# Softmax normalisation and the attention output split in a fused MLA and MoE layer: probability scaling, PSUM evacuation and their semaphores

A Trainium2 kernel in raw Bass, reviewed for correctness before it was run.

## The reference

~~~python
import numpy as np
import jax
import jax.numpy as jnp
def _softmax(x, axis=-1):
    return jax.nn.softmax(x, axis=axis)
def _gelu(x):
    return jax.nn.gelu(x, approximate=True)
def _silu(x):
    return jax.nn.silu(x)
def _sigmoid(x):
    return jax.nn.sigmoid(x)
def _layernorm(x, axis=-1, eps=1e-05):
    m = jnp.mean(x, axis=axis, keepdims=True)
    v = jnp.var(x, axis=axis, keepdims=True)
    return (x - m) / jnp.sqrt(v + eps)
def _scatter_add(tgt, idx, src, axis=0):
    return tgt.at[idx].add(src)
def _segment_sum(src, seg, n):
    return jax.ops.segment_sum(src, seg, n)
kernel_name = 'mk_seq_preln_d1_jaxref_r8_d210f3'
def setup_inputs(seed: int=0):
    np.random.seed(seed)
    _w = jnp.asarray
    def _L0_attn_setup():
        import jax, jax.numpy as jnp
        import numpy as np
        B, S, HID = (2, 256, 256)
        NH, DN, DR, DV, RANK = (16, 128, 64, 128, 64)
        DQK = DN + DR
        SCALE = DQK ** (-0.5)
        EPS = 1e-05
        def _rope(x, theta):
            x1, x2 = (x[..., 0::2], x[..., 1::2])
            c, s = (jnp.cos(theta), jnp.sin(theta))
            return jnp.stack([x1 * c - x2 * s, x1 * s + x2 * c], axis=-1).reshape(x.shape)
        def _layernorm(x, gamma, beta):
            mu = jnp.mean(x, axis=-1, keepdims=True)
            var = jnp.var(x, axis=-1, keepdims=True)
            return (x - mu) * jax.lax.rsqrt(var + EPS) * gamma + beta
        key = jax.random.key(seed)
        ks = jax.random.split(key, 8)
        def xavier(k, fan_in, fan_out, gain=1.0):
            lim = gain * np.sqrt(6.0 / (fan_in + fan_out))
            return jax.random.uniform(k, (fan_in, fan_out), jnp.float32, -lim, lim)
        return {'hidden_states': jax.random.normal(ks[0], (B, S, HID), jnp.float32), 'freqs_cis': jax.random.uniform(ks[1], (S, DR // 2), jnp.float32) * 2.0 * np.pi, 'Wq': xavier(ks[2], HID, NH * DQK), 'Wkv_a': xavier(ks[3], HID, RANK + DR), 'kv_gamma': jnp.ones((RANK,), jnp.float32), 'kv_beta': jnp.zeros((RANK,), jnp.float32), 'Wkv_b': xavier(ks[4], RANK, NH * (DN + DV)), 'Wout': xavier(ks[5], NH * DV, HID, gain=1.0 / np.sqrt(2.0))}
    _L0_attn_in = _L0_attn_setup()
    def _L0_ffn_setup():
        import jax, jax.numpy as jnp
        import numpy as np
        B, S, D = (4, 64, 256)
        E, K, H = (8, 2, 176)
        HS = 2 * 176
        ALPHA = 0.001
        W_SCALE = 0.02
        def _moe_forward(hidden_states, gate_w, w_gate, w_up, w_down, sw_gate, sw_up, sw_down):
            b, s, d = hidden_states.shape
            x = hidden_states.reshape(-1, d)
            T = x.shape[0]
            logits = x @ gate_w
            scores = jax.nn.softmax(logits, axis=-1)
            topk_w, topk_idx = jax.lax.top_k(scores, K)
            mask = jax.nn.one_hot(topk_idx, E, dtype=scores.dtype).sum(axis=1)
            ce = mask.mean(axis=0)
            Pi = scores.mean(axis=0)
            aux_loss = (Pi * ce * E).sum() * ALPHA
            comb = jnp.zeros((T, E), dtype=x.dtype)
            comb = comb.at[jnp.arange(T)[:, None], topk_idx].add(topk_w)
            g = jax.nn.silu(jnp.einsum('td,edh->teh', x, w_gate)) * jnp.einsum('td,edh->teh', x, w_up)
            routed = jnp.einsum('teh,ehd,te->td', g, w_down, comb)
            shared = jax.nn.silu(x @ sw_gate) * (x @ sw_up) @ sw_down
            out = (routed + shared).reshape(b, s, d)
            return (out, aux_loss)
        key = jax.random.key(seed)
        ks = jax.random.split(key, 8)
        rn = lambda k, sh: jax.random.normal(k, sh, dtype=jnp.float32)
        return {'hidden_states': rn(ks[0], (B, S, D)), 'gate_w': rn(ks[1], (D, E)) * W_SCALE, 'w_gate': rn(ks[2], (E, D, H)) * W_SCALE, 'w_up': rn(ks[3], (E, D, H)) * W_SCALE, 'w_down': rn(ks[4], (E, H, D)) * W_SCALE, 'sw_gate': rn(ks[5], (D, HS)) * W_SCALE, 'sw_up': rn(ks[6], (D, HS)) * W_SCALE, 'sw_down': rn(ks[7], (HS, D)) * W_SCALE}
    _L0_ffn_in = _L0_ffn_setup()
    _d = {'L0_attn_hidden_states': _L0_attn_in['hidden_states'], 'L0_attn_freqs_cis': _L0_attn_in['freqs_cis'], 'L0_attn_Wq': _L0_attn_in['Wq'], 'L0_attn_Wkv_a': _L0_attn_in['Wkv_a'], 'L0_attn_kv_gamma': _L0_attn_in['kv_gamma'], 'L0_attn_kv_beta': _L0_attn_in['kv_beta'], 'L0_attn_Wkv_b': _L0_attn_in['Wkv_b'], 'L0_attn_Wout': _L0_attn_in['Wout'], 'L0_ffn_gate_w': _L0_ffn_in['gate_w'], 'L0_ffn_w_gate': _L0_ffn_in['w_gate'], 'L0_ffn_w_up': _L0_ffn_in['w_up'], 'L0_ffn_w_down': _L0_ffn_in['w_down'], 'L0_ffn_sw_gate': _L0_ffn_in['sw_gate'], 'L0_ffn_sw_up': _L0_ffn_in['sw_up'], 'L0_ffn_sw_down': _L0_ffn_in['sw_down']}
    _x0 = _d['L0_attn_hidden_states']
    _d['L0_attn_hidden_states'] = jax.random.normal(jax.random.fold_in(jax.random.key(seed), 1), (8, 256, 256), dtype=_x0.dtype)
    del _x0
    return _d
def reference(L0_attn_hidden_states, L0_attn_freqs_cis, L0_attn_Wq, L0_attn_Wkv_a, L0_attn_kv_gamma, L0_attn_kv_beta, L0_attn_Wkv_b, L0_attn_Wout, L0_ffn_gate_w, L0_ffn_w_gate, L0_ffn_w_up, L0_ffn_w_down, L0_ffn_sw_gate, L0_ffn_sw_up, L0_ffn_sw_down):
    def _L0_attn_ref(hidden_states, freqs_cis, Wq, Wkv_a, kv_gamma, kv_beta, Wkv_b, Wout):
        import jax, jax.numpy as jnp
        import numpy as np
        B, S, HID = (2, 256, 256)
        NH, DN, DR, DV, RANK = (16, 128, 64, 128, 64)
        DQK = DN + DR
        SCALE = DQK ** (-0.5)
        EPS = 1e-05
        def _rope(x, theta):
            x1, x2 = (x[..., 0::2], x[..., 1::2])
            c, s = (jnp.cos(theta), jnp.sin(theta))
            return jnp.stack([x1 * c - x2 * s, x1 * s + x2 * c], axis=-1).reshape(x.shape)
        def _layernorm(x, gamma, beta):
            mu = jnp.mean(x, axis=-1, keepdims=True)
            var = jnp.var(x, axis=-1, keepdims=True)
            return (x - mu) * jax.lax.rsqrt(var + EPS) * gamma + beta
        b, s, _ = hidden_states.shape
        max_len = freqs_cis.shape[0]
        pos = jnp.arange(s) % max_len
        theta = freqs_cis[pos]
        q = (hidden_states @ Wq).reshape(b, s, NH, DQK)
        q_nope, q_rope = (q[..., :DN], q[..., DN:])
        q_rope = _rope(q_rope, theta[None, :, None, :])
        kv = hidden_states @ Wkv_a
        kv_c, k_rope = (kv[..., :RANK], kv[..., RANK:])
        k_rope = _rope(k_rope, theta[None, :, :])
        kv_c = _layernorm(kv_c, kv_gamma, kv_beta)
        kvb = (kv_c @ Wkv_b).reshape(b, s, NH, DN + DV)
        k_nope, v = (kvb[..., :DN], kvb[..., DN:])
        k = jnp.concatenate([k_nope, jnp.broadcast_to(k_rope[:, :, None, :], (b, s, NH, DR))], axis=-1)
        q = jnp.concatenate([q_nope, q_rope], axis=-1)
        scores = jnp.einsum('bthd,bshd->btsh', q, k) * SCALE
        weights = jax.nn.softmax(scores.astype(jnp.float32), axis=2).astype(q.dtype)
        attn = jnp.einsum('btsh,bshd->bthd', weights, v).reshape(b, s, NH * DV)
        return attn @ Wout
    def _L0_ffn_ref(hidden_states, gate_w, w_gate, w_up, w_down, sw_gate, sw_up, sw_down):
        import jax, jax.numpy as jnp
        import numpy as np
        B, S, D = (4, 64, 256)
        E, K, H = (8, 2, 176)
        HS = 2 * 176
        ALPHA = 0.001
        W_SCALE = 0.02
        def _moe_forward(hidden_states, gate_w, w_gate, w_up, w_down, sw_gate, sw_up, sw_down):
            b, s, d = hidden_states.shape
            x = hidden_states.reshape(-1, d)
            T = x.shape[0]
            logits = x @ gate_w
            scores = jax.nn.softmax(logits, axis=-1)
            topk_w, topk_idx = jax.lax.top_k(scores, K)
            mask = jax.nn.one_hot(topk_idx, E, dtype=scores.dtype).sum(axis=1)
            ce = mask.mean(axis=0)
            Pi = scores.mean(axis=0)
            aux_loss = (Pi * ce * E).sum() * ALPHA
            comb = jnp.zeros((T, E), dtype=x.dtype)
            comb = comb.at[jnp.arange(T)[:, None], topk_idx].add(topk_w)
            g = jax.nn.silu(jnp.einsum('td,edh->teh', x, w_gate)) * jnp.einsum('td,edh->teh', x, w_up)
            routed = jnp.einsum('teh,ehd,te->td', g, w_down, comb)
            shared = jax.nn.silu(x @ sw_gate) * (x @ sw_up) @ sw_down
            out = (routed + shared).reshape(b, s, d)
            return (out, aux_loss)
        out, _aux = _moe_forward(hidden_states, gate_w, w_gate, w_up, w_down, sw_gate, sw_up, sw_down)
        return out
    x = L0_attn_hidden_states
    x = x + _L0_attn_ref(_layernorm(x, axis=-1), L0_attn_freqs_cis, L0_attn_Wq, L0_attn_Wkv_a, L0_attn_kv_gamma, L0_attn_kv_beta, L0_attn_Wkv_b, L0_attn_Wout)
    x = x + _L0_ffn_ref(_layernorm(x, axis=-1), L0_ffn_gate_w, L0_ffn_w_gate, L0_ffn_w_up, L0_ffn_w_down, L0_ffn_sw_gate, L0_ffn_sw_up, L0_ffn_sw_down)
    return x
_drawn_inputs = setup_inputs
def setup_inputs(seed=0):
    import zlib
    import numpy as np
    out = dict(_drawn_inputs(seed))
    spreads = {'L0_attn_kv_gamma': (1.0, 0.6), 'L0_attn_kv_beta': (0.0, 0.415)}
    factors = {'L0_attn_freqs_cis': 8.0,
     'L0_attn_Wq': 8.0,
     'L0_attn_Wkv_a': 4.793,
     'L0_ffn_gate_w': 8.0,
     'L0_ffn_w_gate': 8.0,
     'L0_ffn_w_up': 8.0,
     'L0_ffn_w_down': 8.0,
     'L0_ffn_sw_gate': 2.881,
     'L0_ffn_sw_up': 2.851,
     'L0_ffn_sw_down': 2.845}
    for name, (base, spread) in spreads.items():
        noise = np.random.default_rng([zlib.crc32(name.encode()), seed]).standard_normal(out[name].shape)
        drawn = base * np.exp(spread * noise) if base else spread * noise
        out[name] = jnp.asarray(drawn.astype(out[name].dtype))
    for name, factor in factors.items():
        out[name] = (out[name] * factor).astype(out[name].dtype)
    return out
~~~

## The kernel before

This version passed the check below.

Parts that the change does not touch are left out, as marked.

~~~python
from contextlib import ExitStack
import concourse.bass as bass
from concourse import mybir
F32 = mybir.dt.float32
F32R = mybir.dt.float32r
I32 = mybir.dt.int32
ALU = mybir.AluOpType
ACT = mybir.ActivationFunctionType
AX = mybir.AxisListType
P = 128
B, S, D = 8, 256, 256
NT = S // P
KD = D // P
NH, DN, DR, DV, RANK = 16, 128, 64, 128, 64
DQK = DN + DR
NP = NH // 2
HR = DR // 2
PAIRS = B * NP
HEADS = B * NH
E, H = 8, 176
HS = 2 * H
ES = -(-HS // P)
HALF = E // 2
HK = 88
HC = H // HK
TOP = 2
SCALE = float(DQK) ** -0.5
EPS = 1e-5
GROUP = 2
RING = 5
TW = 2 * P + 3 * RANK
ROOM = B * S
TILES = TOP * B * S // P + E - 1
ROWS = E * ROOM + P
WIDE = D + 2
TOKENS = B * S
FIRST = 4
def chunk_rows(m):
    return min(P, HS - m * P)
def flat2(t):
    return t[:, :, :].rearrange("p a b -> p (a b)")
def tile(j):
    return slice(j * P, (j + 1) * P)
class Events:
    def __init__(self, nc, ctx):
        def sem(name):
            return ctx.enter_context(nc.semaphore(name))
        self.in_loaded = [sem(f"in_loaded{b}") for b in range(B)]
        self.xf_stored = sem("xf_stored")
        self.scattered = [sem(f"scattered{n}") for n in range(2)]
        self.out_stored = sem("out_stored")
        self.q_full, self.qraw_done, self.qcos_done, self.qrot_part, self.qrot_done, self.qhi_done, self.qlo_done = map(
            sem, ("q_full", "qraw_done", "qcos_done", "qrot_part", "qrot_done", "qhi_done", "qlo_done"))
        self.small_inv, self.rinv_done, self.norm_full, self.norm_done, self.on_done, self.ohi_done, self.olo_done, self.out_done = map(
            sem, ("small_inv", "rinv_done", "norm_full", "norm_done", "on_done", "ohi_done", "olo_done", "out_done"))
        self.s_full, self.max_done, self.exp_done = map(sem, ("s_full", "max_done", "exp_done"))
        self.t_full, self.phi_done, self.plo_done, self.pv_done = map(sem, ("t_full", "phi_done", "plo_done", "pv_done"))
        self.vara_done, self.rsa_part, self.rsa_done, self.xha_done, self.xa_turned, self.xahi_done, self.xalo_done = map(
            sem, ("vara_done", "rsa_part", "rsa_done", "xha_done", "xa_turned", "xahi_done", "xalo_done"))
        self.kv_full, self.vark_done, self.rsk_part, self.rsk_done, self.kr_done, self.kn_done, self.kp_part, self.kp_done = map(
            sem, ("kv_full", "vark_done", "rsk_part", "rsk_done", "kr_done", "kn_done", "kp_part", "kp_done"))
        self.k_turned, self.khi_done, self.klo_done, self.kvhi_done, self.kvlo_done = map(
            sem, ("k_turned", "khi_done", "klo_done", "kvhi_done", "kvlo_done"))
        self.x2_done, self.varf_done, self.rsf_part, self.rsf_done, self.xhf_done, self.xf_turned, self.xfhi_done, self.xflo_done = map(
# ... lines 65 to 83 left out
PARTS = 3 + 4 * KD
DOWNS = E // 2
class Layer:
    def __init__(self, nc, ctx):
        def sb(name, shape, dt=F32):
            return ctx.enter_context(nc.sbuf_tensor(name, shape, dt))
        def bank(name):
            return ctx.enter_context(nc.psum_tensor(name, [P, 2, S], F32))
# ... lines 92 to 94 left out
        with ExitStack() as early:
            self.wq_hi, self.wq_lo = (early.enter_context(nc.sbuf_tensor(f"wq_{x}", [P, KD, NH, P], F32R)) for x in ("hi", "lo"))
        with ExitStack() as early:
            early.enter_context(nc.sbuf_tensor("md_gap", down, F32R))
            self.md_raw = early.enter_context(nc.sbuf_tensor("md_raw", down, F32))
# ... lines 100 to 103 left out
        with ExitStack() as early:
            def ring(name, shape, count):
                return [early.enter_context(nc.sbuf_tensor(f"{name}{n}", shape, F32)) for n in range(count)]
# ... lines 107 to 111 left out
        with ExitStack() as loaded:
            self.mgu_raw, self.sgu_raw, self.sd_raw = (
                loaded.enter_context(nc.sbuf_tensor(f"{name}_raw", shape, F32)) for name, shape in shapes.items())
# ... lines 115 to 199 left out
def prepare_act(nc, L, act):
# ... lines 201 to 209 left out
    def prep_x(b):
        act.wait_ge(ev.xa_turned, b + 1)
        if b >= 2:
            act.wait_ge(ev.q_full, NP * (b - 1))
        copy(L.xa_hi[b % 2], L.xa_spot(b)[:, :, :]).then_inc(ev.xahi_done, 1)
    def prep_k(b):
        act.wait_ge(ev.k_turned, b + 1)
        if b >= 2:
            act.wait_ge(ev.s_full, NH * (b - 1))
        copy(L.kT_hi[b % 2][:, :], L.k_spot(b)).then_inc(ev.khi_done, 1)
    return prep_normal, prep_x, prep_k
def chains(nc, L, dve):
    vec, bn = nc.vector, L.bn
    def minus_hi(lo, src, hi):
        return vec.tensor_tensor(lo, src, hi.bitcast(F32), ALU.subtract)
    def step(ins, carry=False):
# ... lines 226 to 230 left out
    def moments(src, mean, var, done):
# ... lines 232 to 237 left out
        vec.tensor_scalar(mean[:, :, 0], mean[:, :, 0], -1.0, None, ALU.mult)
        vec.tensor_scalar(var[:, :], mean[:, :, 1], EPS, None, ALU.add).then_inc(done, 1)
    return step, moments, minus_hi
def prepare_dve(nc, L, dve):
# ... lines 242 to 249 left out
    def prep_x(b):
        dve.wait_ge(ev.xahi_done, b + 1)
        minus_hi(L.xa_lo[b % 2], L.xa_spot(b)[:, :, :], L.xa_hi[b % 2]).then_inc(ev.xalo_done, 1)
    def prep_kv(b):
        dve.wait_ge(ev.kv_full, b + 1)
# ... lines 255 to 275 left out
    def prep_k(b):
        dve.wait_ge(ev.khi_done, b + 1)
        minus_hi(L.kT_lo[b % 2][:, :], L.k_spot(b), L.kT_hi[b % 2][:, :]).then_inc(ev.klo_done, 1)
    return prep_moments, prep_x, prep_kv, prep_rot, prep_kn, prep_k
def rounding(nc, L):
# ... lines 281 to 379 left out
ROPE_STEPS = KD
HEAD_LOADS = 16 * (KD + 2)
# ... lines 382 to 388 left out
def front_sp(nc, L, F, d, sp):
# ... lines 390 to 392 left out
    def load_heads(g):
# ... lines 394 to 398 left out
        for k in range(KD):
            sp.dma_start(L.wq_raw[g % RING][:, k, :, :],
                         d["Wq"].rearrange("(k p) (h n) -> p k h n", p=P, h=NH)[:, k, heads, :]).then_inc(F.heads_in[g], 16)
        if g >= 1:
            load_wout(F, sp, d, g)
# ... lines 404 to 450 left out
def front_pe(nc, L, F, pe, beside):
# ... lines 452 to 475 left out
    def multiply(h):
        pe.wait_ge(F.w_evac, h + 1)
        if h >= 2:
            pe.wait_ge(F.wlo_done, h - 1)
        to, t = flat2(F.made[h % 2]), F.turned[h % 2]
        for k in range(KD):
# ... lines 482 to 491 left out
def front_dve(nc, L, F, dve, beside, clear):
# ... lines 493 to 520 left out
    step(vec.scalar_tensor_tensor(an, tu, -(two_pi - first - second), an, ALU.mult, ALU.add))
    vec.tensor_scalar(an, an, 3.1415925, -3.1415925, ALU.min, ALU.max).then_inc(F.angle_done, 1)
    dve.wait_ge(F.angle_done, 1)
    step(vec.scalar_tensor_tensor(tu, an, -1.0, an, ALU.mult, ALU.min))
    vec.tensor_scalar(tu, tu, two_pi / 4, None, ALU.add).then_inc(F.cos_angle, 1)
    clear()
    dve.wait_ge(F.const_step, 8)
# ... lines 528 to 539 left out
    def trig():
# ... lines 541 to 543 left out
        vec.tensor_scalar(L.qsin[even, :], L.ps_m[even, 0, :], -SCALE, None, ALU.mult)
        vec.tensor_scalar(L.qsin[odd, :], L.ps_m[odd, 0, :], SCALE, None, ALU.mult).then_inc(F.trig_set, 1)
        vec.tensor_copy(L.kcos[:, :, :], F.cos4[:, :, 0, :])
        vec.tensor_copy(L.ksin[:, :, :], F.sin4[:, :, 0, :])
    trig()
    for h in range(NH):
# ... lines 550 to 554 left out
        vec.tensor_tensor(L.wo_lo[rows, h // 2, :], prod[rows, KD * RANK:KD * RANK + D],
                          L.wo_hi[rows, h // 2, :].bitcast(F32), ALU.subtract).then_inc(F.wlo_done, 1)
        if h % GROUP == GROUP - 1:
            g = h // GROUP
            dve.wait_ge(F.rope_hi, ROPE_STEPS * (g + 1))
            for k in range(KD):
                hi, lo, src = rope_of(L, g, k)
                vec.tensor_tensor(lo, src, hi.bitcast(F32), ALU.subtract).then_inc(F.rope_lo, 1)
        if h == 0:
            small()
        beside(h)
def front_pool(nc, L, F, pool, beside):
    gp, ev = nc.gpsimd, L.events
    gp.memset(L.ident[:, :], 0.0).then_inc(F.ident_step, 1)
    pool.wait_ge(F.ident_step, 1)
    gp.affine_select(out=L.ident[:, :], in_=L.ident[:, :], compare_op=ALU.not_equal, fill=1.0, base=0,
                     pattern=[[-1, P]], channel_multiplier=1).then_inc(F.ident_step, 1)
    gp.memset(L.one[:, :], 1.0).then_inc(ev.ones_set, 1)
    gp.memset(L.ones[:, :].bitcast(F32), 1.0).then_inc(ev.ones_set, 1)
    gp.memset(F.before_f[:, :], 1.0).then_inc(F.const_step, 1)
    at = 0
    for count, stride, base, down in ((E, ROOM, 0, 0), (ROOM // P, P, 0, 0), (TILES, 1, 0, 0), (1, 1, 0, 1), (TILES, P, TOP * TOKENS, 1),
                                      (NT, P, 0, 1)):
        gp.iota(F.counts_i[:, at:at + count], [[stride, count]], base=base, channel_multiplier=down).then_inc(F.const_step, 1)
        at += count
    pool.wait_ge(F.const_step, 7)
# ... lines 581 to 585 left out
    for g in range(NH // GROUP):
        pool.wait_ge(F.heads_in[g], HEAD_LOADS)
        for k in range(KD):
            hi, _, src = rope_of(L, g, k)
            gp.tensor_copy(hi, src).then_inc(F.rope_hi, 1)
        beside(g)
def loop(nc, L, d):
    ev = L.events
    with ExitStack() as ctx:
        def sb(name, shape, dt=F32):
            return ctx.enter_context(nc.sbuf_tensor(name, shape, dt))
        xs = nc.dram_tensor("routed_in", (ROWS, WIDE), F32, kind="Internal").ap()
        ys = nc.dram_tensor("routed_out", (TOP * TOKENS + TILES * P, D), F32, kind="Internal").ap()
        xfs = nc.dram_tensor("normal_turned", (B, P, 2 * KD * S), F32, kind="Internal").ap()
# ... lines 600 to 619 left out
        with ExitStack() as attending:
            def at(name, shape, dt=F32):
                return attending.enter_context(nc.sbuf_tensor(name, shape, dt))
            qswap = [at(f"qswap{n}", [P, 2, S]) for n in range(2)]
            qf = [at(f"qf{n}", [P, 2, S]) for n in range(2)]
            q_hi, q_lo = ([at(f"q_{x}{n}", [P, 2, S], F32R) for n in range(2)] for x in ("hi", "lo"))
            probs = [at(f"probs{n}", [P, NT, S]) for n in range(3)]
            with ExitStack() as early:
                F = Front(nc, L, lambda name, shape, dt=F32: early.enter_context(nc.sbuf_tensor(name, shape, dt)),
                          lambda name: ctx.enter_context(nc.semaphore(name)))
            pT_hi, pT_lo = ([at(f"pT_{x}{n}", [P, NT, S], F32R) for n in range(3)] for x in ("hi", "lo"))
            rinv_1 = [at(f"rinv_1{n}", [P, NT, 2]) for n in range(2)]
            rinv = [at(f"rinv{n}", [P, NT, 2, RANK]) for n in range(2)]
            norm = at("norm", [P, S])
            on = [at(f"on{n}", [P, S]) for n in range(2)]
            o_hi, o_lo = ([at(f"o_{x}{n}", [P, S], F32R) for n in range(2)] for x in ("hi", "lo"))
        gate, unit = ([sb(f"{name}{n}", [P, S]) for n in range(2)] for name in ("gate", "unit"))
        u_hi, u_lo = ([sb(f"u_{x}{n}", [P, S], F32R) for n in range(3)] for x in ("hi", "lo"))
        act_g, u_g = ([sb(f"{name}{n}", [P, H]) for n in range(2)] for name in ("act_g", "u_g"))
        xg = [sb(f"xg{n}", [P, WIDE]) for n in range(4)]
        xt_hi, xt_lo = ([sb(f"xt_{x}{n}", [P, KD, P], F32R) for n in range(3)] for x in ("hi", "lo"))
        ut_hi, ut_lo = ([sb(f"ut_{x}{n}", [P, HC, P], F32R) for n in range(2)] for x in ("hi", "lo"))
        yb = [sb(f"yb{n}", [P, D]) for n in range(3)]
        passed, part = (sb(name, [P, TILES, E]) for name in ("passed", "part"))
# ... lines 644 to 672 left out
        def batch(b):
            return 0 <= b < B
        def pair(g):
            return 0 <= g < PAIRS
        block = ctx.enter_context(nc.Block())
        @block.sync
        def _(sp):
# ... lines 680 to 683 left out
            def load_turned(b):
                if b < 2:
                    sp.wait_ge(ev.q_full, PAIRS - NP * (1 - b))
                elif b < 6:
                    sp.wait_ge(ev.out_done, PAIRS)
                else:
                    sp.wait_ge(ev.gu_full, ES * (b - 5))
# ... lines 691 to 704 left out
            def clear():
                sp.wait_ge(ev.zeros_set, 3)
                sp.dma_start(xs[:, :].rearrange("(e n) m -> n e m", n=P)[:, 0:E * ROOM // P + 1:ROOM // P, :],
                             xhat_g[:, 0:1, :].to_broadcast([P, E + 1, WIDE])).then_inc(ev.cleared, 16)
            def gather(b):
                sp.dma_start(got[b][:, :, :, :].rearrange("p k j m -> p (k j) m"),
# ... lines 711 to 741 left out
        def _(pe):
            prep_turn, prep_kv, prep_k = prepare_pe(nc, L, pe)
            def query(g):
# ... lines 745 to 747 left out
                if i == 0:
                    pe.wait_ge(F.wlo_done, 2 * p + 2)
                    pe.wait_ge(F.rope_lo, ROPE_STEPS * (p + 1))
                if g >= 1:
# ... lines 752 to 758 left out
            def scores(h):
# ... lines 760 to 762 left out
                if g % NP == 0 and n == 0:
                    pe.wait_ge(ev.klo_done, i + 1)
                if h >= 2:
                    pe.wait_ge(ev.exp_done, h - 1)
                for j in range(NT):
                    last = three(L.ps_s[h % 2][:, j, :],
                                 [(q_hi[g % 2][:, n, tile(j)], q_lo[g % 2][:, n, tile(j)], L.kT_hi[i % 2][:, :], L.kT_lo[i % 2][:, :])])
                last.then_inc(ev.s_full, 1)
            def turn(h):
                pe.wait_ge(ev.exp_done, h + 1)
                if h >= 2:
                    pe.wait_ge(ev.plo_done, h - 1)
                for c in range(NT):
                    for j in range(NT):
                        last = nc.tensor.transpose(turned[h % 2][:, c, tile(j)], probs[h % 3][:, j, tile(c)], L.ident[:, :])
                last.then_inc(ev.t_full, 1)
            def attend(h):
                g, n = divmod(h, 2)
                i = g // NP
                pe.wait_ge(ev.plo_done, h + 1)
                if n == 0:
                    pe.wait_ge(ev.norm_done, g + 1)
                if n == 0 and g % NP == 0:
                    pe.wait_ge(ev.kvlo_done, i + 1)
                hi, lo = L.kv_hi[i % 2], L.kv_lo[i % 2]
                wide = "p n c -> p (n c)"
                last = three(L.ps_o[:, 0, :],
                             [(hi[:, c, half[n], :].rearrange(wide), lo[:, c, half[n], :].rearrange(wide),
                               pT_hi[h % 3][:, c, :], pT_lo[h % 3][:, c, :]) for c in range(NT)], start=n == 0, stop=n == 1, skip=True)
                last.then_inc(ev.pv_done, 1)
            def norms(g):
                if g == 0:
                    pe.wait_ge(F.wlo_done, NH)
                pe.wait_ge(ev.rinv_done, g + 1)
                if g >= 1:
                    pe.wait_ge(ev.on_done, g)
                for j in range(NT):
                    last = nc.tensor.transpose(L.ps_o[:, 1, tile(j)], rinv[g % 2][:, j, :, :].rearrange("p n c -> p (n c)"), L.ident[:, :])
                last.then_inc(ev.norm_full, 1)
            def project(g):
                i, p = divmod(g, NP)
                pe.wait_ge(ev.olo_done, g + 1)
                if p == 0 and i >= 1:
                    pe.wait_ge(ev.x2_done, i)
                for j in range(NT):
                    last = three(L.ps_y[:, j, :], [(o_hi[g % 2][:, tile(j)], o_lo[g % 2][:, tile(j)], L.wo_hi[:, p, :], L.wo_lo[:, p, :])],
                                 start=p == 0 and j == 0, stop=p == NP - 1, skip=True)
                last.then_inc(ev.out_done, 1)
            def turn_f(b):
                pe.wait_ge(ev.xhf_done, b + 1)
# ... lines 813 to 832 left out
            def gate_up(b, m):
# ... lines 834 to 836 left out
                if n == 0:
                    pe.wait_ge(ev.qcos_done, PAIRS)
                    pe.wait_ge(ev.part_lo, splits_upto(L, 2))
                elif n == 1:
                    pe.wait_ge(ev.exp_done, HEADS)
                elif n >= 3:
                    pe.wait_ge(ev.unit_done, n - 2)
# ... lines 844 to 850 left out
            def down(b, m):
                n = ES * b + m
                pe.wait_ge(ev.ulo_done, n + 1)
                if n == 0:
                    pe.wait_ge(ev.exp_done, HEADS)
                if m == 0 and b >= 2:
                    pe.wait_ge(ev.acc_done, b - 1)
# ... lines 858 to 911 left out
            for g in range(PAIRS):
# ... lines 913 to 922 left out
                    prep_kv(i + 1)
                if r == 5 and batch(i + 1):
                    prep_k(i + 1)
                if routed(i, r) == 6 and batch(i - 1):
                    turn_f(i - 1)
                if routed(i, r) == 7 and batch(i - 1):
                    logits(i - 1)
                if pair(g + 4):
                    query(g + 4)
                if pair(g - 1):
                    norms(g - 1)
                if pair(g + 1):
                    scores(2 * (g + 1) + 1)
                if pair(g - 3):
                    project(g - 3)
                turn(2 * g)
                if pair(g - 1):
                    attend(2 * (g - 1))
                    attend(2 * (g - 1) + 1)
            turn(HEADS - 1)
            gate_up(0, 0)
            project(PAIRS - 3)
            norms(PAIRS - 1)
            attend(HEADS - 2)
            attend(HEADS - 1)
            project(PAIRS - 2)
            gate_up(0, 1)
            gate_up(0, 2)
            project(PAIRS - 1)
            rank(B - 2)
            gate_up(1, 0)
            down(0, 0)
# ... lines 955 to 1000 left out
        def _(act):
# ... lines 1002 to 1004 left out
            def swap(g):
# ... lines 1006 to 1008 left out
                copy(qswap[g % 2][even, :, :], L.ps_q[odd, :, :])
                copy(qswap[g % 2][odd, :, :], L.ps_q[even, :, :]).then_inc(ev.qraw_done, 1)
            def query_hi(g):
                act.wait_ge(ev.qrot_done, g + 1)
                if g >= 2:
                    act.wait_ge(ev.s_full, 2 * g - 2)
                copy(q_hi[g % 2][:, :, :], qf[g % 2][:, :, :]).then_inc(ev.qhi_done, 1)
            def exps(h):
                act.wait_ge(ev.max_done, h + 1)
                if h >= 3:
                    act.wait_ge(ev.t_full, h - 2)
                for j in range(NT):
                    last = nc.scalar.activation(probs[h % 3][:, j, :], L.ps_s[h % 2][:, j, :], ACT.Exp,
                                                bias=nmax[:, h % NH, j:j + 1], accum_out=rsum[:, h % NH, j:j + 1])
                last.then_inc(ev.exp_done, 1)
            def probs_hi(h):
                act.wait_ge(ev.t_full, h + 1)
                if h >= 3:
                    act.wait_ge(ev.pv_done, h - 2)
                copy(pT_hi[h % 3][:, :, :], turned[h % 2][:, :, :]).then_inc(ev.phi_done, 1)
            def norm_out(g):
                act.wait_ge(ev.norm_full, g + 1)
                if g >= 1:
                    act.wait_ge(ev.on_done, g)
                copy(norm[:, :], L.ps_o[:, 1, :]).then_inc(ev.norm_done, 1)
            def attended_hi(g):
                act.wait_ge(ev.on_done, g + 1)
                if g >= 2:
                    act.wait_ge(ev.out_done, g - 1)
                copy(o_hi[g % 2][:, :], on[g % 2][:, :]).then_inc(ev.ohi_done, 1)
            def normal_f(b):
                act.wait_ge(ev.rsf_done, b + 1)
                if b == 1:
                    act.wait_ge(ev.cleared, 16)
                if b >= 2:
                    act.wait_ge(ev.scattered[b % 2], 64 * (b // 2))
                    act.wait_ge(ev.xf_turned, b - 1)
                for j in range(NT):
                    last = nc.scalar.activation(xhat_of[b][:, j, 0:D], L.x2[:, b, j, :], ACT.Identity, scale=rstd_f[:, j:j + 1], bias=off_f[:, j:j + 1])
                last.then_inc(ev.xhf_done, 1)
            def turned_hi(b):
                act.wait_ge(ev.xf_turned, b + 1)
                if b >= 1:
                    act.wait_ge(ev.xf_stored, 16 * b)
                    act.wait_ge(ev.logits_full, b)
                copy(xf_hi, misc[:, :, :]).then_inc(ev.xfhi_done, 1)
            def gate_exp(b):
                act.wait_ge(ev.lmax_done, b + 1)
# ... lines 1057 to 1067 left out
            def unit_hi(b, m):
# ... lines 1069 to 1071 left out
                if n >= 3:
                    act.wait_ge(ev.down_done, n - 2)
                copy(u_hi[n % 3][0:rows, :], unit[n % 2][0:rows, :]).then_inc(ev.uhi_done, 1)
            def rows_hi(j):
                act.wait_ge(ev.xt_full, j + 1)
                if j >= 3:
                    act.wait_ge(ev.g_full, j - 2)
                copy(xt_hi[j % 3][:, :, :].rearrange("p k n -> p (k n)"), ps_x[j % 2][:, 0, :]).then_inc(ev.xthi_done, 1)
            def rows_act(j):
                act.wait_ge(ev.g_full, j + 1)
# ... lines 1082 to 1084 left out
            def units_hi(j):
                act.wait_ge(ev.ut_full, j + 1)
                if j >= 2:
                    act.wait_ge(ev.y_full, j - 1)
                copy(ut_hi[j % 2][0:HK, :, :].rearrange("p c n -> p (c n)"), ps_u[j % 2][0:HK, 0, :]).then_inc(ev.uthi_done, 1)
            def rows_out(j):
                act.wait_ge(ev.y_full, j + 1)
                if j >= 3:
                    act.wait_ge(ev.y_stored[j % 3], 16 * (j // 3))
                copy(yb[j % 3][:, :], ps_e[j % 2][:, 0, :]).then_inc(ev.y_done, 1)
            def beside(h):
                if h == 2:
# ... lines 1097 to 1110 left out
            for g in range(PAIRS):
                i, r = divmod(g, NP)
                exps(2 * g + 1)
                if pair(g + 2):
                    query_hi(g + 2)
                if pair(g - 1):
                    probs_hi(2 * (g - 1) + 1)
                if pair(g - 2):
                    attended_hi(g - 2)
                if pair(g + 1):
                    exps(2 * (g + 1))
                if pair(g - 1):
                    norm_out(g - 1)
                if r == 4 and batch(i - 1):
                    normal_f(i - 1)
                if r == 0 and i >= 1 and batch(i + 1):
                    prep_normal(i + 1)
                if g in part_round:
                    split_hi(part_round[g])
                if r == 2 and batch(i + 1):
                    prep_x(i + 1)
                if r == 5 and batch(i + 1):
                    prep_k(i + 1)
                if routed(i, r) == 6 and batch(i - 1):
                    turned_hi(i - 1)
                if routed(i, r) == 7 and batch(i - 1):
                    gate_exp(i - 1)
                if pair(g + 4):
                    swap(g + 4)
                probs_hi(2 * g)
            probs_hi(HEADS - 1)
            attended_hi(PAIRS - 2)
            norm_out(PAIRS - 1)
            silu(0, 0)
            attended_hi(PAIRS - 1)
            unit_hi(0, 0)
            silu(0, 1)
            unit_hi(0, 1)
            split_hi(PARTS + 3)
            silu(0, 2)
            normal_f(B - 1)
            unit_hi(0, 2)
# ... lines 1153 to 1180 left out
        def _(dve):
# ... lines 1182 to 1189 left out
                vec.tensor_tensor(qf[g % 2][:, :, :], L.ps_q[:, :, :], L.qcos[:, :].unsqueeze(1).to_broadcast([P, 2, S]),
                                  ALU.mult).then_inc(ev.qcos_done, 1)
            def maxima(h):
                dve.wait_ge(ev.s_full, h + 1)
                vec.tensor_reduce(nmax[:, h % NH, :], L.ps_s[h % 2][:, :, :], AX.X, ALU.max, negate=True).then_inc(ev.max_done, 1)
            def inverse(g):
                p = g % NP
                dve.wait_ge(ev.exp_done, 2 * g + 2)
                if g >= 2:
                    dve.wait_ge(ev.rinv_done, g - 1)
                vec.reciprocal(rinv_1[g % 2][:, :, :], rsum[:, 2 * p:2 * p + 2, :].rearrange("p n j -> p j n")).then_inc(ev.small_inv, 1)
            def spread(g):
                dve.wait_ge(ev.small_inv, g + 1)
                if g >= 2:
                    dve.wait_ge(ev.norm_full, g - 1)
                vec.tensor_reduce(rinv[g % 2][:, :, :, :].rearrange("p j n c -> p (j n) c"),
                                  rinv_1[g % 2][:, :, :].rearrange("p j n -> p (j n)").unsqueeze(2).unsqueeze(3).to_broadcast([P, 2 * NT, RANK, 1]),
                                  AX.X, ALU.max).then_inc(ev.rinv_done, 1)
            def probs_lo(h):
                dve.wait_ge(ev.phi_done, h + 1)
                minus_hi(pT_lo[h % 3][:, :, :], turned[h % 2][:, :, :], pT_hi[h % 3][:, :, :]).then_inc(ev.plo_done, 1)
            def attended(g):
                dve.wait_ge(ev.pv_done, 2 * g + 2)
                dve.wait_ge(ev.norm_done, g + 1)
                if g >= 2:
                    dve.wait_ge(ev.olo_done, g - 1)
                vec.tensor_tensor(on[g % 2][:, :], L.ps_o[:, 0, :], norm[:, :], ALU.mult).then_inc(ev.on_done, 1)
            def residual(b):
                dve.wait_ge(ev.out_done, NP * (b + 1))
                vec.tensor_tensor(L.x2[:, b, :, :], L.ps_y[:, :, :], L.x2[:, b, :, :], ALU.add).then_inc(ev.x2_done, 1)
            def moments_f(b):
                dve.wait_ge(ev.x2_done, b + 1)
                if b >= 1:
                    dve.wait_ge(ev.rsf_done, b)
                moments(lambda j: L.x2[:, b, j, :], mean_f, var_f, ev.varf_done)
            def turned_lo(b):
                dve.wait_ge(ev.xfhi_done, b + 1)
                minus_hi(xf_lo, misc[:, :, :], xf_hi).then_inc(ev.xflo_done, 1)
            def gate_max(b):
                dve.wait_ge(ev.logits_full, b + 1)
                vec.tensor_reduce(lmax[:, :], misc[:, 0, 0:NT * E].rearrange("p (j e) -> p j e", j=NT), AX.X, ALU.max,
                                  negate=True).then_inc(ev.lmax_done, 1)
            def masks(b):
# ... lines 1233 to 1246 left out
                step(vec.tensor_scalar(both[:, :, :], rest2[:, :, 0:E], 1.5, None, ALU.is_ge))
                vec.tensor_tensor(choice[:, 1, :, :], both[:, :, :].bitcast(F32), choice[:, 0, :, :], ALU.subtract).then_inc(ev.masks_done, 1)
            def places(b):
                dve.wait_ge(ev.rank_full, b + 1)
# ... lines 1251 to 1260 left out
            def tokens(b):
                if b == 1:
                    dve.wait_ge(ev.cleared, 16)
                if b >= 2:
                    dve.wait_ge(ev.scattered[b % 2], 64 * (b // 2))
                vec.tensor_scalar(xhat_of[b][:, :, D], L.token[:, :], float(b * TOP * S), None, ALU.add).then_inc(ev.tags_done, 1)
            def by_expert(values):
                return values.unsqueeze(1).to_broadcast([P, TILES, E])
# ... lines 1269 to 1276 left out
            def table_tiles():
# ... lines 1278 to 1281 left out
                step(vec.tensor_reduce(expert_f[:, :], passed[:, :, :], AX.X, ALU.add))
                vec.tensor_scalar(expert_i[:, :], expert_f[0:1, :], float(E - 1), None, ALU.min).then_inc(ev.table_done, 1)
            def table_rows():
                vec.tensor_tensor(first_f[:, :], L.tile_no[:, :], begun[:, :], ALU.subtract)
# ... lines 1286 to 1313 left out
            def unit_lo(b, m):
# ... lines 1315 to 1317 left out
                if n >= 3:
                    dve.wait_ge(ev.down_done, n - 2)
                minus_hi(u_lo[n % 3][0:rows, :], unit[n % 2][0:rows, :], u_hi[n % 3][0:rows, :]).then_inc(ev.ulo_done, 1)
            def accumulate(b):
                dve.wait_ge(ev.down_done, ES * (b + 1))
# ... lines 1323 to 1372 left out
                    prep_moments(1)
                    maxima(0)
                if h == 14:
                    maxima(1)
            front_dve(nc, L, F, dve, beside, clear)
            for g in range(PAIRS):
                i, r = divmod(g, NP)
                if pair(g + 3):
                    query_cos(g + 3)
                if pair(g - 2):
                    attended(g - 2)
                inverse(g)
                if pair(g + 1):
                    maxima(2 * (g + 1))
                spread(g)
                if pair(g - 1):
                    probs_lo(2 * (g - 1))
                    probs_lo(2 * (g - 1) + 1)
                if r == 2 and batch(i - 1):
                    residual(i - 1)
                if r == 3 and batch(i + 1):
                    prep_kv(i + 1)
                if r == 4 and batch(i + 1):
                    prep_rot(i + 1)
                if r == 3 and batch(i - 1):
                    moments_f(i - 1)
                if r == 5 and batch(i + 2):
                    prep_moments(i + 2)
# ... lines 1401 to 1411 left out
                    gate_max(i - 1)
                if r == 5 and batch(i - 1):
                    tokens(i - 1)
                if r == 4 and batch(i + 1):
                    prep_kn(i + 1)
                if r == 1 and batch(i - 2):
                    places(i - 2)
                if pair(g + 1):
                    maxima(2 * (g + 1) + 1)
            attended(PAIRS - 2)
            probs_lo(HEADS - 2)
            probs_lo(HEADS - 1)
            units(0, 0)
            masks(B - 2)
            attended(PAIRS - 1)
            unit_lo(0, 0)
            units(0, 1)
            places(B - 2)
            residual(B - 1)
            moments_f(B - 1)
            unit_lo(0, 1)
            units(0, 2)
            split_lo(PARTS + 3)
            tokens(B - 1)
# ... lines 1436 to 1490 left out
        def _(pool):
# ... lines 1492 to 1496 left out
            def rotate(g):
                pool.wait_ge(ev.qraw_done, g + 1)
                qs, to = qswap[g % 2][:, :, :], qf[g % 2][:, :, :]
                gp.tensor_tensor(qs, qs, L.qsin[:, :].unsqueeze(1).to_broadcast([P, 2, S]), ALU.mult).then_inc(ev.qrot_part, 1)
                pool.wait_ge(ev.qrot_part, g + 1)
                pool.wait_ge(ev.qcos_done, g + 1)
                gp.tensor_tensor(to, to, qs, ALU.add).then_inc(ev.qrot_done, 1)
            def query_lo(g):
                pool.wait_ge(ev.qhi_done, g + 1)
                gp.tensor_tensor(q_lo[g % 2][:, :, :], qf[g % 2][:, :, :], q_hi[g % 2][:, :, :].bitcast(F32), ALU.subtract).then_inc(ev.qlo_done, 1)
            def attended_lo(g):
                pool.wait_ge(ev.ohi_done, g + 1)
                gp.tensor_tensor(o_lo[g % 2][:, :], on[g % 2][:, :], o_hi[g % 2][:, :].bitcast(F32), ALU.subtract).then_inc(ev.olo_done, 1)
            def scatter(b, n):
                if n == 0:
                    pool.wait_ge(ev.slots_done, b + 1)
                    pool.wait_ge(ev.tags_done, 2 * (b + 1))
                    pool.wait_ge(ev.xhf_done, b + 1)
                if b == 0 and n == 0:
                    pool.wait_ge(ev.cleared, 16)
                k, j = divmod(n, NT)
                gp.indirect_dma_start(xs[:, :], bass.IndirectOffsetOnAxis(L.slots[:, b, k, j:j + 1], 0), xhat_of[b][:, j, :], None
                                      ).then_inc(ev.scattered[b % 2], 16)
            def rows_home(j):
                pool.wait_ge(ev.y_done, j + 1)
                pool.wait_ge(ev.to_done, j + 1)
                gp.indirect_dma_start(ys[:, :], bass.IndirectOffsetOnAxis(to[:, j:j + 1], 0), yb[j % 3][:, :], None).then_inc(ev.y_stored[j % 3], 16)
            def beside(g):
                if g == -1:
# ... lines 1526 to 1544 left out
            for g in range(PAIRS):
                i, r = divmod(g, NP)
                if r == 4 and batch(i + 1):
                    power_k(i + 1)
                if r == 4 and batch(i - 1):
                    power_f(i - 1)
                if r == 5 and batch(i + 1):
                    prep_kp(i + 1)
                if r == 7 and batch(i + 1):
                    prep_latents(i + 1)
                if r == 7 and batch(i + 2):
                    power_a(i + 2)
                if pair(g - 3):
                    attended_lo(g - 3)
                if pair(g + 3):
                    rotate(g + 3)
                if pair(g + 2):
                    query_lo(g + 2)
                light = (2, 3, 6, 8) if i < B - 1 else (2, 3, 5, 6)
                if r in light and batch(i - 2):
                    scatter(i - 2, light.index(r))
                if r == 0 and batch(i - 3):
                    scatter(i - 3, 3)
            attended_lo(PAIRS - 3)
            attended_lo(PAIRS - 2)
            attended_lo(PAIRS - 1)
            power_f(B - 1)
            for b in (B - 2, B - 1):
                for n in range(TOP * NT):
                    scatter(b, n)
            for j in range(TILES):
                rows_home(j)
def layer(nc, d):
    with ExitStack() as ctx:
        L = Layer(nc, ctx)
        L.parts = expert_parts(L, d)
        loop(nc, L, d)
_INS = {"L0_attn_hidden_states": "x", "L0_attn_freqs_cis": "freqs", "L0_attn_Wq": "Wq", "L0_attn_Wkv_a": "Wkv_a",
# ... lines 1583 to 1585 left out
def kernel(**inputs):
# ... lines 1587 to 1591 left out
    for name, short in _INS.items():
        a = np.ascontiguousarray(inputs[name])
        arrays[f"{short}_dram"] = a
        d[short] = nc.dram_tensor(f"{short}_dram", a.shape, F32, kind="ExternalInput").ap()
    d["out"] = nc.dram_tensor("out_dram", (B, S, D), F32, kind="ExternalOutput").ap()
# ... lines 1597 to 1600 left out
~~~

## The change

The change normalises the softmax before the probabilities are transposed. The vector engine multiplies each head's `probs` rows in place by the reciprocal of the row sum, a per-partition scalar. The old path of spreading the reciprocals, transposing them, copying them out and multiplying them into the output is removed. `ps_o` then already holds the normalised latents, so the scalar engine rounds `o_hi` straight from PSUM and the vector engine takes `o_lo` from the same bank, which relieves PE, ACT and Pool and frees three sets of buffers.

~~~diff
--- before.py
+++ after.py
@@ -50,10 +50,10 @@
         self.scattered = [sem(f"scattered{n}") for n in range(2)]
         self.out_stored = sem("out_stored")
         self.q_full, self.qraw_done, self.qcos_done, self.qrot_part, self.qrot_done, self.qhi_done, self.qlo_done = map(
             sem, ("q_full", "qraw_done", "qcos_done", "qrot_part", "qrot_done", "qhi_done", "qlo_done"))
-        self.small_inv, self.rinv_done, self.norm_full, self.norm_done, self.on_done, self.ohi_done, self.olo_done, self.out_done = map(
-            sem, ("small_inv", "rinv_done", "norm_full", "norm_done", "on_done", "ohi_done", "olo_done", "out_done"))
+        self.small_inv, self.scaled, self.ohi_done, self.olo_done, self.out_done = map(
+            sem, ("small_inv", "scaled", "ohi_done", "olo_done", "out_done"))
         self.s_full, self.max_done, self.exp_done = map(sem, ("s_full", "max_done", "exp_done"))
         self.t_full, self.phi_done, self.plo_done, self.pv_done = map(sem, ("t_full", "phi_done", "plo_done", "pv_done"))
         self.vara_done, self.rsa_part, self.rsa_done, self.xha_done, self.xa_turned, self.xahi_done, self.xalo_done = map(
             sem, ("vara_done", "rsa_part", "rsa_done", "xha_done", "xa_turned", "xahi_done", "xalo_done"))
@@ -628,11 +628,8 @@
                 F = Front(nc, L, lambda name, shape, dt=F32: early.enter_context(nc.sbuf_tensor(name, shape, dt)),
                           lambda name: ctx.enter_context(nc.semaphore(name)))
             pT_hi, pT_lo = ([at(f"pT_{x}{n}", [P, NT, S], F32R) for n in range(3)] for x in ("hi", "lo"))
             rinv_1 = [at(f"rinv_1{n}", [P, NT, 2]) for n in range(2)]
-            rinv = [at(f"rinv{n}", [P, NT, 2, RANK]) for n in range(2)]
-            norm = at("norm", [P, S])
-            on = [at(f"on{n}", [P, S]) for n in range(2)]
             o_hi, o_lo = ([at(f"o_{x}{n}", [P, S], F32R) for n in range(2)] for x in ("hi", "lo"))
         gate, unit = ([sb(f"{name}{n}", [P, S]) for n in range(2)] for name in ("gate", "unit"))
         u_hi, u_lo = ([sb(f"u_{x}{n}", [P, S], F32R) for n in range(3)] for x in ("hi", "lo"))
         act_g, u_g = ([sb(f"{name}{n}", [P, H]) for n in range(2)] for name in ("act_g", "u_g"))
@@ -768,9 +765,9 @@
                     last = three(L.ps_s[h % 2][:, j, :],
                                  [(q_hi[g % 2][:, n, tile(j)], q_lo[g % 2][:, n, tile(j)], L.kT_hi[i % 2][:, :], L.kT_lo[i % 2][:, :])])
                 last.then_inc(ev.s_full, 1)
             def turn(h):
-                pe.wait_ge(ev.exp_done, h + 1)
+                pe.wait_ge(ev.scaled, h + 1)
                 if h >= 2:
                     pe.wait_ge(ev.plo_done, h - 1)
                 for c in range(NT):
                     for j in range(NT):
@@ -779,27 +776,20 @@
             def attend(h):
                 g, n = divmod(h, 2)
                 i = g // NP
                 pe.wait_ge(ev.plo_done, h + 1)
-                if n == 0:
-                    pe.wait_ge(ev.norm_done, g + 1)
+                if h == 0:
+                    pe.wait_ge(F.wlo_done, NH)
+                if n == 0 and g >= 1:
+                    pe.wait_ge(ev.olo_done, g)
                 if n == 0 and g % NP == 0:
                     pe.wait_ge(ev.kvlo_done, i + 1)
                 hi, lo = L.kv_hi[i % 2], L.kv_lo[i % 2]
                 wide = "p n c -> p (n c)"
                 last = three(L.ps_o[:, 0, :],
                              [(hi[:, c, half[n], :].rearrange(wide), lo[:, c, half[n], :].rearrange(wide),
                                pT_hi[h % 3][:, c, :], pT_lo[h % 3][:, c, :]) for c in range(NT)], start=n == 0, stop=n == 1, skip=True)
                 last.then_inc(ev.pv_done, 1)
-            def norms(g):
-                if g == 0:
-                    pe.wait_ge(F.wlo_done, NH)
-                pe.wait_ge(ev.rinv_done, g + 1)
-                if g >= 1:
-                    pe.wait_ge(ev.on_done, g)
-                for j in range(NT):
-                    last = nc.tensor.transpose(L.ps_o[:, 1, tile(j)], rinv[g % 2][:, j, :, :].rearrange("p n c -> p (n c)"), L.ident[:, :])
-                last.then_inc(ev.norm_full, 1)
             def project(g):
                 i, p = divmod(g, NP)
                 pe.wait_ge(ev.olo_done, g + 1)
                 if p == 0 and i >= 1:
@@ -928,10 +918,8 @@
                 if routed(i, r) == 7 and batch(i - 1):
                     logits(i - 1)
                 if pair(g + 4):
                     query(g + 4)
-                if pair(g - 1):
-                    norms(g - 1)
                 if pair(g + 1):
                     scores(2 * (g + 1) + 1)
                 if pair(g - 3):
                     project(g - 3)
@@ -941,9 +929,8 @@
                     attend(2 * (g - 1) + 1)
             turn(HEADS - 1)
             gate_up(0, 0)
             project(PAIRS - 3)
-            norms(PAIRS - 1)
             attend(HEADS - 2)
             attend(HEADS - 1)
             project(PAIRS - 2)
             gate_up(0, 1)
@@ -1025,18 +1012,13 @@
                 act.wait_ge(ev.t_full, h + 1)
                 if h >= 3:
                     act.wait_ge(ev.pv_done, h - 2)
                 copy(pT_hi[h % 3][:, :, :], turned[h % 2][:, :, :]).then_inc(ev.phi_done, 1)
-            def norm_out(g):
-                act.wait_ge(ev.norm_full, g + 1)
-                if g >= 1:
-                    act.wait_ge(ev.on_done, g)
-                copy(norm[:, :], L.ps_o[:, 1, :]).then_inc(ev.norm_done, 1)
             def attended_hi(g):
-                act.wait_ge(ev.on_done, g + 1)
+                act.wait_ge(ev.pv_done, 2 * g + 2)
                 if g >= 2:
                     act.wait_ge(ev.out_done, g - 1)
-                copy(o_hi[g % 2][:, :], on[g % 2][:, :]).then_inc(ev.ohi_done, 1)
+                copy(o_hi[g % 2][:, :], L.ps_o[:, 0, :]).then_inc(ev.ohi_done, 1)
             def normal_f(b):
                 act.wait_ge(ev.rsf_done, b + 1)
                 if b == 1:
                     act.wait_ge(ev.cleared, 16)
@@ -1118,10 +1100,8 @@
                 if pair(g - 2):
                     attended_hi(g - 2)
                 if pair(g + 1):
                     exps(2 * (g + 1))
-                if pair(g - 1):
-                    norm_out(g - 1)
                 if r == 4 and batch(i - 1):
                     normal_f(i - 1)
                 if r == 0 and i >= 1 and batch(i + 1):
                     prep_normal(i + 1)
@@ -1139,9 +1119,8 @@
                     swap(g + 4)
                 probs_hi(2 * g)
             probs_hi(HEADS - 1)
             attended_hi(PAIRS - 2)
-            norm_out(PAIRS - 1)
             silu(0, 0)
             attended_hi(PAIRS - 1)
             unit_hi(0, 0)
             silu(0, 1)
@@ -1195,26 +1174,22 @@
             def inverse(g):
                 p = g % NP
                 dve.wait_ge(ev.exp_done, 2 * g + 2)
                 if g >= 2:
-                    dve.wait_ge(ev.rinv_done, g - 1)
+                    dve.wait_ge(ev.scaled, 2 * g - 2)
                 vec.reciprocal(rinv_1[g % 2][:, :, :], rsum[:, 2 * p:2 * p + 2, :].rearrange("p n j -> p j n")).then_inc(ev.small_inv, 1)
-            def spread(g):
+            def scale(h):
+                g, n = divmod(h, 2)
                 dve.wait_ge(ev.small_inv, g + 1)
-                if g >= 2:
-                    dve.wait_ge(ev.norm_full, g - 1)
-                vec.tensor_reduce(rinv[g % 2][:, :, :, :].rearrange("p j n c -> p (j n) c"),
-                                  rinv_1[g % 2][:, :, :].rearrange("p j n -> p (j n)").unsqueeze(2).unsqueeze(3).to_broadcast([P, 2 * NT, RANK, 1]),
-                                  AX.X, ALU.max).then_inc(ev.rinv_done, 1)
+                for j in range(NT):
+                    last = vec.tensor_scalar(probs[h % 3][:, j, :], probs[h % 3][:, j, :], rinv_1[g % 2][:, j, n:n + 1], None, ALU.mult)
+                last.then_inc(ev.scaled, 1)
             def probs_lo(h):
                 dve.wait_ge(ev.phi_done, h + 1)
                 minus_hi(pT_lo[h % 3][:, :, :], turned[h % 2][:, :, :], pT_hi[h % 3][:, :, :]).then_inc(ev.plo_done, 1)
-            def attended(g):
-                dve.wait_ge(ev.pv_done, 2 * g + 2)
-                dve.wait_ge(ev.norm_done, g + 1)
-                if g >= 2:
-                    dve.wait_ge(ev.olo_done, g - 1)
-                vec.tensor_tensor(on[g % 2][:, :], L.ps_o[:, 0, :], norm[:, :], ALU.mult).then_inc(ev.on_done, 1)
+            def attended_lo(g):
+                dve.wait_ge(ev.ohi_done, g + 1)
+                minus_hi(o_lo[g % 2][:, :], L.ps_o[:, 0, :], o_hi[g % 2][:, :]).then_inc(ev.olo_done, 1)
             def residual(b):
                 dve.wait_ge(ev.out_done, NP * (b + 1))
                 vec.tensor_tensor(L.x2[:, b, :, :], L.ps_y[:, :, :], L.x2[:, b, :, :], ALU.add).then_inc(ev.x2_done, 1)
             def moments_f(b):
@@ -1378,17 +1353,18 @@
             for g in range(PAIRS):
                 i, r = divmod(g, NP)
                 if pair(g + 3):
                     query_cos(g + 3)
-                if pair(g - 2):
-                    attended(g - 2)
                 inverse(g)
                 if pair(g + 1):
                     maxima(2 * (g + 1))
-                spread(g)
+                scale(2 * g)
+                scale(2 * g + 1)
                 if pair(g - 1):
                     probs_lo(2 * (g - 1))
                     probs_lo(2 * (g - 1) + 1)
+                if pair(g - 2):
+                    attended_lo(g - 2)
                 if r == 2 and batch(i - 1):
                     residual(i - 1)
                 if r == 3 and batch(i + 1):
                     prep_kv(i + 1)
@@ -1417,14 +1393,14 @@
                 if r == 1 and batch(i - 2):
                     places(i - 2)
                 if pair(g + 1):
                     maxima(2 * (g + 1) + 1)
-            attended(PAIRS - 2)
+            attended_lo(PAIRS - 2)
             probs_lo(HEADS - 2)
             probs_lo(HEADS - 1)
             units(0, 0)
             masks(B - 2)
-            attended(PAIRS - 1)
+            attended_lo(PAIRS - 1)
             unit_lo(0, 0)
             units(0, 1)
             places(B - 2)
             residual(B - 1)
@@ -1503,11 +1479,8 @@
                 gp.tensor_tensor(to, to, qs, ALU.add).then_inc(ev.qrot_done, 1)
             def query_lo(g):
                 pool.wait_ge(ev.qhi_done, g + 1)
                 gp.tensor_tensor(q_lo[g % 2][:, :, :], qf[g % 2][:, :, :], q_hi[g % 2][:, :, :].bitcast(F32), ALU.subtract).then_inc(ev.qlo_done, 1)
-            def attended_lo(g):
-                pool.wait_ge(ev.ohi_done, g + 1)
-                gp.tensor_tensor(o_lo[g % 2][:, :], on[g % 2][:, :], o_hi[g % 2][:, :].bitcast(F32), ALU.subtract).then_inc(ev.olo_done, 1)
             def scatter(b, n):
                 if n == 0:
                     pool.wait_ge(ev.slots_done, b + 1)
                     pool.wait_ge(ev.tags_done, 2 * (b + 1))
@@ -1553,10 +1526,8 @@
                 if r == 7 and batch(i + 1):
                     prep_latents(i + 1)
                 if r == 7 and batch(i + 2):
                     power_a(i + 2)
-                if pair(g - 3):
-                    attended_lo(g - 3)
                 if pair(g + 3):
                     rotate(g + 3)
                 if pair(g + 2):
                     query_lo(g + 2)
@@ -1564,11 +1535,8 @@
                 if r in light and batch(i - 2):
                     scatter(i - 2, light.index(r))
                 if r == 0 and batch(i - 3):
                     scatter(i - 3, 3)
-            attended_lo(PAIRS - 3)
-            attended_lo(PAIRS - 2)
-            attended_lo(PAIRS - 1)
             power_f(B - 1)
             for b in (B - 2, B - 1):
                 for n in range(TOP * NT):
                     scatter(b, n)
~~~

## The check

The check is the build for the chip, then a run in the instruction-level simulator with its race detector on. The run must end, and the outputs must be finite and agree with the reference within bounds. The ways it can end:

A. it passes
B. a data race: two accesses to the same memory (SBUF, PSUM or DRAM) that nothing orders, a PSUM bank conflict among them
C. a semaphore race: a wait that different increments can meet, or an increment or clear that is not ordered with a wait and can change what the wait sees
D. deadlock or hang: instructions wait on each other for ever, whether the build finds the cycle, the simulator stops, or the run times out
E. NaN or inf turns up in an output or on the way
F. wrong values: finite, but they differ from the reference by more than the check allows
G. a read of memory that was never written or still holds another tile's data, or an access out of bounds
H. the build refuses the kernel: no space, an operand or instruction that the hardware rules do not allow, or a check of the builder such as low-precision accumulation
I. the chip stops the program with an error

## The review, before the run

**Deadlock.** The new edge is `pe.wait_ge(ev.scaled, h + 1)` in `turn`.
- In DVE round g, `scale(2g)` follows `query_cos(g+3)`, `inverse(g)` and `maxima(2g+2)`.
- `inverse(g)` needs `exps(2g+1)`, the first item of ACT round g. That needs `turn(2g-2)` and `maxima(2g+1)`, both from round g-1.
- `maxima(2g+2)` needs `scores(2g+2)`. Only odd heads' scores appear in the visible loop body, so the even ones must sit in the elided top of the PE round, ahead of `turn(2g)`.
- `scores(2g+3)` already made PE wait for all of DVE round g-1, so `scaled` adds little.
- `attended_lo(g-2)` in DVE round g needs `attended_hi(g-2)` in ACT round g. That needs `attend(2g-3)` and `project(g-4)`, both in PE round g-1.
- `attend(2g-2)` in PE round g waits for `olo_done` g-1, which is that same `attended_lo(g-2)`. It directly follows the `probs_lo` calls that the attends need anyway.

Tail: `attend(126)` needs `olo_done` 63, from `attended_lo(62)`. That needs `attended_hi(62)`, with `pv_done` 126 and `out_done` 61, both reached in PE round 63. `attended_hi(63)` needs `out_done` 62, which `project(61)` gives before the last attends. No cycle.

**`probs`, three buffers.** `exps(h)` waits for `t_full` h-2, so `turn(h-3)` has read the buffer. That turn waited for `scaled` h-2, so the in-place write was finished too. `scale` runs after `exp_done` 2g+2, which `inverse` waited for on the same engine. Only the second j instruction increments; `exps` relies on the same in-order completion.

**`rinv_1`, two buffers.** `inverse(g)` waits for `scaled` 2g-2, which is complete after `scale(2g-3)`, the last reader of that slot. Reciprocal to scale is ordered by `small_inv` g+1.

**`ps_o`.** PE fills it, `pv_done` 2g+2 releases ACT, `ohi_done` releases DVE and `olo_done` releases the next `attend`. The two readers are serialised, so the bank sees no ACT/DVE collision of the kind described in the Trainium skill, "PSUM — Partial Sum Buffer". The subtraction has one PSUM input. The front's wait `F.wlo_done` NH moved into `attend(0)`, now the first loop write to the bank. Only `scores(5)` and `turn(2)` run between the old and new places, on other tensors.

**`o_hi`, `o_lo`.** `attended_hi(g)` waits for `out_done` g-1, so `project(g-2)` has read both slots. The write of `o_lo` is covered through `ohi_done`.

**Addresses.** Dropping `rinv`, `norm` and `on` moves `o_hi` and `o_lo` down by 5120 bytes a partition, the start of `o_hi0` onto the end of Front's `angle`. The first write comes after `attend(1)`, which follows the whole DVE front, and DVE waited there for Pool's `rope_hi`. Of the late tensors, only `gate`, `unit`, `u_hi` and `u_lo` visibly start before `out_done` 64. They occupy the first 10240 bytes, over `qswap`, `qf` and `q_hi0`, and do not move. Space only shrinks.

**Lost implicit ordering.** Pool no longer waits on `ohi_done`, and DVE no longer waits on Pool's `olo_done`. `maxima(2g+2)` still implies `query_lo(g+1)` through `scores`, so DVE knows Pool's progress up to round g-1. Pool's key and latent work should depend on DVE's `kn_done` or `kr_done`. Those come from rounds after `attended_lo` has implied the previous batch's `pv_done`.

**Values.** Partitions of `probs[:, j, :]` are query tokens, and `rinv_1[:, j, n:n+1]` is the same token and head, since `rsum[:, 2p+n, j]` matches `h % NH`. The multiplication commutes with the sum over keys. Row sums are at least 1, so the reciprocal is finite. The hi/lo split keeps its relative precision.

**Counts.** `scaled` reaches 128, `olo_done` 64 and `small_inv` 64, each from one engine. No shown line names a removed semaphore.

Least trust: the elided code, which might lean on an ordering or an event that went away with `norms`, `norm_out` and Pool's `attended_lo`.

A 0.88, B 0.04, C 0.01, D 0.03, E 0.005, F 0.01, G 0.01, H 0.01, I 0.005

Forecast: A.

## The result

The version passed the check. It also gave the right result on a Trainium2 chip.

## Why

The version passed the check and gave the right result on a chip. What follows is why the shown lines hold; the slips named are not run.

**Round order between DVE, ACT and PE.** In DVE code order, `attended_lo(g - 2)` stands after both `probs_lo` calls of round g and ahead of `maxima(2 * (g + 1) + 1)`.
- It waits for `ohi_done` g-1, from `attended_hi(g - 2)` in ACT round g. That stands after `exps(2 * g + 1)`, whose maximum came from DVE round g-1.
- `attended_hi(g - 2)` needs `pv_done` 2g-2, from `attend(2g-3)`, and `out_done` g-3, from `project(g-4)`. Both are in PE round g-1, so these waits point backwards.
- One round earlier would close a cycle. `attended_lo(g - 1)` in DVE round g would wait for ACT round g+1, where `attended_hi(g - 1)` stands behind `exps(2g+3)`. That waits for `maxima(2g+3)`, which stands later in DVE round g than the waiting instruction.

**The bank behind `L.ps_o[:, 0, :]`.** Before the change, `norm_done` held back the next `attend`, because `norms` itself waited for `on_done`. With that chain gone, `pe.wait_ge(ev.olo_done, g)` does the work. ACT reads after `pe`'s `pv_done` 2g+2, DVE reads after `ohi_done` g+1, and PE overwrites only after both. Without the new wait, nothing shown would keep an `attend(2g)` inside the loop off a bank still being read. Had `attended_lo` waited on `pv_done` instead of `ohi_done`, ACT and DVE could have read one bank together, and `o_hi` might not have been written.

**The engine of the low part.** The subtraction now reads PSUM, and the change moves it from Pool to DVE. Left on Pool it would have been an operand that engine cannot reach.

**`rinv_1` and the scalar read.** `scale` reads a `[P, 1]` slice that the reciprocal wrote on the same engine. `dve.wait_ge(ev.small_inv, g + 1)` orders the two. The Trainium skill, "VectorE: DVE Perf Modes", reports that such a scalar is read stale when the very next vector instruction uses it with no semaphore between, and that one intervening vector instruction also removed this. Here `maxima` stands between the two in every round but the last. Reuse of the slot is covered by `scaled` 2g-2, which counts heads 0 to 2g-3, the last of pair g-2.

**`probs`.** `turn` now waits for `scaled` instead of `exp_done`. Had it kept `exp_done`, the transpose could have read rows that were not yet scaled. `exps(h)` waits for `t_full` h-2, so `turn(h-3)` has read the buffer, and that turn had waited for its scaling. Source and destination of the scaling are the same slice, so each element is written where it was read.

**Values.** `probs[h % 3][:, j, :]` has query tokens on its partitions, and `rinv_1[g % 2][:, j, n:n + 1]` is that token's reciprocal for head 2g+n. A swap of `j` and `n` would also be in bounds and would give finite, wrong numbers.

**The front.** `F.wlo_done` NH moved from `norms(0)` to `attend(0)`, which is now the first shown write of the loop to this bank.

**Not settled.** The even heads' `scores`, the odd heads' `turn` (all but `turn(HEADS - 1)`) and the first waits of `scores` are on lines left out. The pass shows they fit, not how. No run shown leaves a wait out, and no timing is shown.

## On a chip

The check's race detector counts an unordered PSUM bank conflict as a fault, and it reported none. On a chip such a conflict matters: the Trainium skill, "PSUM — Partial Sum Buffer", says colliding reads mostly return wrong data, near the edge of the overlap even with no error raised. Here the chain `pv_done`, `ohi_done`, `olo_done` in the code keeps PE, ACT and DVE apart on `ps_o`. The version was also run on a Trainium2 chip and gave the right result.

## The review in hindsight

The forecast was right. The deciding step was following the new wait in `attend` back through `attended_lo(g-2)`, `attended_hi(g-2)`, and to `attend(2g-3)` and `project(g-4)` in PE round g-1, with the tail counted separately at pairs 61 to 63. That closed the deadlock, and the sentence "PE fills it, `pv_done` 2g+2 releases ACT, `ohi_done` releases DVE and `olo_done` releases the next `attend`" closed the bank.

The review also asked what the removed waits had ordered by the way, and checked the shifted SBUF addresses by byte count. Two of those answers lean on lines left out: that `maxima(2g+2)` "still implies `query_lo(g+1)` through `scores`", and that Pool's key and latent work "should depend on" DVE's events. The second is marked as an expectation, and the first is stated as fact. The pass found no race in either place, though it does not show which line orders them.

It did not say that placing `attended_lo` one round earlier would deadlock, which would have shown how much the placement matters.

## What to carry to other kernels

When a stage is removed from a pipeline, list what its waits ordered besides its own data, such as the release of a PSUM bank, and find the line that now does each job. When a PSUM tile gains a second reader on another engine, chain the readers and let the next writer wait for the last one. When work moves to another engine, place its wait in that engine's code order, follow what it waits for back through every engine, and check that the path does not reach an instruction that stands later in that same code order. A per-partition scalar made by the same vector engine still needs a semaphore wait or an explicit drain before it is read.
